# A change to a kernel

A Trainium2 kernel in Tile for eight cores. Each change is traced through the code before it is run; then its result is given, and at the end why.

## The inputs

From the reference program:

~~~python
kernel_name = 'mk_hybrid_d1_jaxref_r4_cc963f'
~~~

The reference program's inputs, by name, type and shape, before any split over the cores:

~~~text
L0_attn_a_x: bfloat16 [8, 512, 256]
L0_attn_a_w_qkv: bfloat16 [256, 768]
L0_attn_a_w_out: bfloat16 [256, 256]
L0_attn_a_pos_bias: bfloat16 [44, 16]
L0_attn_a_scale_embed: bfloat16 [44, 16]
L0_attn_a_if_gain: bfloat16 [16]
L0_attn_b_Wq: bfloat16 [256, 256]
L0_attn_b_bq: bfloat16 [256]
L0_attn_b_Wk: bfloat16 [256, 256]
L0_attn_b_bk: bfloat16 [256]
L0_attn_b_Wv: bfloat16 [256, 256]
L0_attn_b_bv: bfloat16 [256]
L0_attn_b_Wo: bfloat16 [256, 256]
L0_attn_b_bo: bfloat16 [256]
L0_ffn_enc_W: bfloat16 [256, 512]
L0_ffn_enc_b: bfloat16 [512]
L0_ffn_s2c_W: bfloat16 [512, 64]
L0_ffn_s2c_b: bfloat16 [64]
L0_ffn_rW1: bfloat16 [64, 64]
L0_ffn_rb1: bfloat16 [64]
L0_ffn_rW2: bfloat16 [64, 8]
L0_ffn_rb2: bfloat16 [8]
L0_ffn_We1: bfloat16 [8, 64, 256]
L0_ffn_be1: bfloat16 [8, 256]
L0_ffn_We2: bfloat16 [8, 256, 64]
L0_ffn_be2: bfloat16 [8, 64]
L0_ffn_c2s_W: bfloat16 [64, 512]
L0_ffn_c2s_b: bfloat16 [512]
L0_ffn_dec_W: bfloat16 [512, 256]
L0_ffn_dec_b: bfloat16 [256]
L0_ffn_ln_g: bfloat16 [256]
L0_ffn_ln_b: bfloat16 [256]
~~~

## The kernel

This version passes the check below. Lines that stand in the diff are not repeated here, as marked.

~~~python
import numpy as np
import ml_dtypes
import concourse.bass as bass
import concourse.tile as tile
from concourse import mybir
from concourse.kernels.custom_comms.mesh import tile_mesh_allgather_device
BF = mybir.dt.bfloat16
FH = mybir.dt.float16
F32 = mybir.dt.float32
ALU = mybir.AluOpType
ACTF = mybir.ActivationFunctionType
AX = mybir.AxisListType
NEG = -1e38
OFFS = list(range(41)) + [128, 96, 384]
EPS = 1e-5
PW = 424
def input_shard_spec():
    return {"L0_attn_a_x": (("core_a", "core_b", "hbm"), None, None)}
def V(ap, *dims):
    return bass.AP(ap.tensor, ap.offset, [list(ap.ap[0])] + [list(d) for d in dims])
def const_table():
    t = np.zeros((128, 1024), np.float32)
    p = np.arange(128)
    t[:, 0:128] = np.eye(128)
    t[:, 128:136] = (p[:, None] // 16) == np.arange(8)[None, :]
    t[:, 136:180] = np.where(p[:, None] < np.array(OFFS)[None, :], NEG, 0.0)
    t[:, 180:308] = np.where(np.arange(128)[None, :] > p[:, None], NEG, 0.0)
    t[:, 308:436] = np.where(np.arange(128)[None, :] < p[:, None], NEG, 0.0)
    for r in range(4):
        t[r, 436 + 128 * r:436 + 128 * r + 128] = 1.0
    return t[:, :948].astype(ml_dtypes.bfloat16)
# ... lines 32 to 47 stand in the diff
    def R(shape, tag, dt=BF, bufs=2):
# ... lines 49 to 140 stand in the diff
    qT = W([128, 2, 512], "qT", FH)
    kTe = W([128, 2, 608], "kTe", FH)
    kTo = W([128, 2, 610], "kTo", FH)
    dve.memset(xnT[:, :, 0:96], 0.0)
    dve.memset(kTe[:, :, 0:96], 0.0)
    dve.memset(kTo[:, :, 0:98], 0.0)
    prod = [W([128, 41, PW], "prod%d" % c, FH) for c in range(2)]
# ... lines 148 to 165 stand in the diff
    pe.transpose(ps[:, 0:44], serep[:].rearrange("p a b -> p (a b)"), ident[0:44, 0:44])
    seT = W([128, 44], "seT", F32)
    dve.tensor_scalar(seT[:], ps[:, 0:44], 0.25, 0.25, ALU.mult, ALU.add)
    Wj = W([128, 44, 8], "Wj", FH)
    bm = cst[:, 128:136]
    dve.tensor_tensor(Wj[:], V(seT[:], [1, 44], [0, 8]), V(bm, [0, 44], [1, 8]), ALU.mult)
    dve.tensor_copy(IB[0:16, :].rearrange("p (j h) -> p j h", h=16), V(ident[0:16, 0:16], [0, 44], [1, 16]))
# ... lines 173 to 213 stand in the diff
    fin = W([128, 4, 256], "fin")
    def ln_stats(src, eps):
        st = R([128, 6], "lnst", F32, 3)
        dve.bn_stats(st[:], src)
        mv = R([128, 2], "lnmv", F32, 3)
        dve.bn_aggr(mv[:], st[:])
        ve = R([128, 1], "lnve", F32, 3)
        pool.tensor_scalar(ve[:], mv[:, 1:2], eps, 1.0, ALU.add, ALU.mult)
        rs = R([128, 1], "lnrs", F32, 3)
        pool.tensor_tensor(rs[:], ve[:], mhalf[:], ALU.pow)
        return mv, rs
    def ln(src):
        mv, rs = ln_stats(src, EPS)
        xn = R([128, 256], "xn", FH, 3)
        dve.tensor_scalar(xn[:], src, mv[:, 0:1], rs[:], ALU.subtract, ALU.mult)
        return xn
    def transpose2(xn, dst):
        ps = small(FH)
        for k in range(2):
            pe.transpose(ps[:, 128 * k:128 * k + 128], xn[:, 128 * k:128 * k + 128], identh[:])
        act.copy(dst, ps[:, 0:256].rearrange("p (k t) -> p k t", k=2))
    def a_qkv(i):
        t0 = 128 * i
        xn = ln(xb[:, i, :])
        transpose2(xn, xnT[:, :, 96 + t0:96 + t0 + 128])
        xs = lambda k, a=0: xnT[:, k, 96 + t0 - a:96 + t0 - a + 128]
        ps = small()
        for m in range(4):
            for k in range(2):
                mm(ps[:, 128 * m:128 * m + 128], wqkv[:, k, 128 * m:128 * m + 128], xs(k), m == 0 and k == 0, k == 1)
        pv = ps[:].rearrange("p (m t) -> p m t", m=4)
        act.copy(qT[:, :, t0:t0 + 128], pv[:, 0:2, :])
        act.copy(kTe[:, :, 96 + t0:96 + t0 + 128], pv[:, 2:4, :])
        act.copy(kTo[:, :, 97 + t0:97 + t0 + 128], pv[:, 2:4, :])
        ps = small()
        for k in range(2):
            mm(ps[:, 0:256], xs(k), wqkv[:, k, 512:768], k == 0, k == 1)
        for k in range(2):
            mm(ps[:, 256:512], xs(k, 96), wqkv[:, k, 512:768], False, k == 1)
        act.copy(vaug[i][:, :, 0:16], ps[:, 0:256].rearrange("p (h d) -> p h d", d=16))
        act.copy(v96[i][:, :, 0:16], ps[:, 256:512].rearrange("p (h d) -> p h d", d=16))
    far_of = {0: [42], 1: [41, 42], 2: [41, 42], 3: [41, 42, 43]}
    farp = {}
    def a_prods(i):
        t0 = 128 * i
        p0 = 128 * (i % 3)
        for c in range(2):
            q = qT[:, c, t0:t0 + 128]
            for lo, hi, eng in ((0, 33, dve), (33, 41, pool)):
                for par in range(2):
                    js = [j for j in range(lo, hi) if j % 2 == par]
                    n, j0 = len(js), js[0]
                    o = V(prod[c][:, j0, p0:p0 + 1], [2 * PW, n], [1, 128])
                    if par == 0:
                        kk = kTe[:, c, 96 + t0 - j0:96 + t0 - j0 + 1]
                    else:
                        kk = kTo[:, c, 97 + t0 - j0:97 + t0 - j0 + 1]
                    eng.tensor_tensor(o, V(q, [0, n], [1, 128]), V(kk, [-2, n], [1, 128]), ALU.mult)
                    if i == 3:
                        o = V(prod[c][:, j0, 384:385], [2 * PW, n], [1, 40])
                        eng.tensor_tensor(o, V(q, [0, n], [1, 40]), V(kk, [-2, n], [1, 40]), ALU.mult)
        for jj in far_of[i]:
            fp = R([128, 2, 128], "farp%d" % jj, FH, 2)
            d = OFFS[jj]
            if jj == 42:
                kk = kTe[:, :, t0:t0 + 128]
            else:
                kk = kTe[:, :, 96 + t0 - d:96 + t0 - d + 128]
            pool.tensor_tensor(fp[:], qT[:, :, t0:t0 + 128], kk, ALU.mult)
            farp[(i, jj)] = fp
    farw = {}
    def a_tlayout(i):
        t0 = 128 * i
        p0 = 128 * (i % 3)
        J = 44 if i == 3 else 43
        ps = big()
        bmt = BM0 if i == 0 else pb
        mm(ps[:, 0:512], ident, bmt[:, 0:512], True, False)
        mm(ps[:, 512:16 * J], ident, bmt[:, 512:16 * J], True, False)
        for jj in list(range(41)) + far_of[i]:
            for c in range(2):
                l = prod[c][:, jj, p0:p0 + 128] if jj < 41 else farp[(i, jj)][:, c, :]
                mm(ps[:, jj * 16 + 8 * c:jj * 16 + 8 * c + 8], l, Wj[:, jj, :], False, True)
        nm = R([128, 16], "negm", BF, 2)
        dve.tensor_reduce(nm[:], V(ps[:], [1, 16], [16, J]), AX.X, ALU.max, negate=True)
        pt = small(BF)
        pe.transpose(pt[0:16, 0:128], nm[:], ident)
        act.copy(mT[0:16, t0:t0 + 128], pt[0:16, 0:128])
        fj = far_of[i]
        lo, n = fj[0], len(fj)
        ft = R([128, 3, 16], "ft", F32, 2)
        dve.tensor_tensor(ft[:, 0:n, :], V(ps[:, lo * 16:lo * 16 + 1], [16, n], [1, 16]), V(nm[:], [0, n], [1, 16]), ALU.add)
        fe = R([128, 3, 16], "fe", FH, 2)
        act.activation(fe[:, 0:n, :], ft[:, 0:n, :], ACTF.Exp)
        ws = []
        for a, jj in enumerate(fj):
            w = R([128, 16, 17], "farw%d" % jj, FH, 2)
            vv = v96[i] if jj == 42 else vaug[i - 1] if jj == 41 else vaug[0]
            pool.tensor_tensor(w[:], V(fe[:, a, :], [1, 16], [0, 17]), vv[:], ALU.mult)
            ws.append(w)
        farw[i] = ws
    def a_slayout(i):
        s0 = 128 * i
        p0 = 128 * (i % 3)
        ps = big()
        for b in range(2):
            js = range(0, 32) if b == 0 else range(32, 41)
            first = True
            for jj in js:
                for c in range(2):
                    mm(ps[:, jj * 16 + 8 * c:jj * 16 + 8 * c + 8], prod[c][:, jj, p0 + jj:p0 + jj + 128], Wj[:, jj, :], first, False)
                    first = False
        for jj in range(41):
            mm(ps[:, jj * 16:jj * 16 + 16], mT[:, s0 + jj:s0 + jj + 128], IB[:, jj * 16:jj * 16 + 16], False, True)
        P = R([128, 656], "Pa", FH, 2)
        act.activation(P[:], ps[:, 0:656], ACTF.Exp)
        d = dsh[i][:]
        sp.dma_start(out=bass.AP(d.tensor, d.offset, [[1168, 128], [1, 656]]), in_=P[:])
        for q in range(4):
# ... lines 333 to 339 stand in the diff
            mm(o[:, 17 * h:17 * h + 17], V(AT[i][:, h:h + 1], [16, 128]), vaug[i][:, h, :], False, i == 0)
        if i > 0:
            for h in range(16):
                mm(o[0:40, 17 * h:17 * h + 17], V(AT[i - 1][:, 2048 + h:2049 + h], [16, 40]), vaug[i - 1][:, h, :], False, True)
        ov = o[:, 0:272].rearrange("p (h d) -> p h d", d=17)
        rl = R([128, 16], "rl", F32, 2)
        dve.reciprocal(rl[:], ov[:, :, 16])
        pool.tensor_tensor(rl[:], rl[:], gainb[:], ALU.mult)
        on = R([128, 256], "on", FH, 2)
        dve.tensor_tensor(on[:].rearrange("p (h d) -> p h d", d=16), ov[:, :, 0:16], V(rl[:], [1, 16], [0, 16]), ALU.mult)
        oT = R([128, 2, 128], "oT", FH, 2)
        transpose2(on, oT[:])
        ps = small()
# ... lines 353 to 358 stand in the diff
        transpose2(xn, xt[:])
        ps = small()
        mm(ps[:], encb[:], blockones, True, False)
        for m in range(4):
            for k in range(2):
                mm(ps[:, 128 * m:128 * m + 128], encW[:, k, 128 * m:128 * m + 128], xt[:, k, :], False, k == 1)
        th = R([128, 4, 128], "th", FH, 2)
# ... lines 366 to 395 stand in the diff
        dve.tensor_copy(lg[:], ps[:, 0:8])
        m8 = R([128, 8], "m8", F32, 2)
        dve.max(m8[:], lg[:])
        nm = R([128, 1], "rnm", F32, 2)
        pool.tensor_scalar(nm[:], m8[:, 0:1], -1.0, 0.0, ALU.mult, ALU.add)
        ex = R([128, 8], "rex", F32, 2)
        act.activation(ex[:], lg[:], ACTF.Exp, bias=nm[:])
        gm = R([128, 8], "gm", F32, 2)
        gs = R([128, 1], "gs", F32, 2)
        dve.scalar_tensor_tensor(gm[:], lg[:], m8[:, 1:2], ex[:], ALU.is_ge, ALU.mult, accum_out=gs[:])
        gr = R([128, 1], "gr", F32, 2)
        dve.reciprocal(gr[:], gs[:])
        gates = R([128, 8], "gates", F32, 2)
# ... lines 409 to 420 stand in the diff
        for e in range(8):
            mm(ps[0:64, 0:128], ge[:, e, :], ident, e == 0, e == 7)
        of = R([64, 128], "of", FH, 2)
        act.copy(of[:], ps[0:64, 0:128])
        ps = small()
        mm(ps[:], c2sb[:], blockones, True, False)
        for m in range(4):
            mm(ps[:, 128 * m:128 * m + 128], c2sW[:, 128 * m:128 * m + 128], of[:], False, True)
        th2 = R([128, 4, 128], "th2", FH, 2)
        act.activation(th2[:].rearrange("p m t -> p (m t)"), ps[:], ACTF.Tanh, scale=0.5)
        ps = small()
        mm(ps[:, 0:256], ones[0:1, 0:128], drow_hi[:], True, False)
        mm(ps[:, 0:256], ones[0:1, 0:128], drow_lo[:], False, False)
        for k in range(4):
            mm(ps[:, 0:256], th2[:, k, :], decW[:, k, :], False, k == 3)
        dt_ = R([128, 256], "dth", F32, 2)
        act.activation(dt_[:], ps[:, 0:256], ACTF.Tanh, scale=0.25)
        mv, rs = ln_stats(dt_[:], 4 * EPS)
        xpb = R([128, 256], "xpb", F32, 2)
        pool.tensor_tensor(xpb[:], xin, lnb[:], ALU.add)
        u = R([128, 256], "lnu", F32, 2)
        dve.scalar_tensor_tensor(u[:], dt_[:], mv[:, 0:1], lng[:], ALU.subtract, ALU.mult)
        dve.scalar_tensor_tensor(xout, u[:], rs[:], xpb[:], ALU.mult, ALU.add)
    qTb = W([128, 4, 512], "qTb", FH)
# ... lines 445 to 452 stand in the diff
        xt = R([128, 2, 128], "fxT", FH, 2)
        transpose2(xn, xt[:])
        for n, dst, sc in (("q", qTb, 0.25), ("k", kTb, 1.0)):
            ps = small()
            wf = Wp[n][:].rearrange("p k h d -> p k (h d)")
            bf = brow[n][:].rearrange("p h d -> p (h d)")
            for g in range(4):
                o = ps[:, 128 * g:128 * g + 128]
                mm(o, bf[:, 128 * g:128 * g + 128], ones[0:1, 0:128], g == 0, False)
                for k in range(2):
                    mm(o, wf[:, k, 128 * g:128 * g + 128], xt[:, k, :], False, k == 1)
            act.activation(dst[:, :, t0:t0 + 128], ps[:].rearrange("p (g t) -> p g t", g=4), ACTF.Copy, scale=sc)
        ps = small()
        mm(ps[:, 0:256], ones[0:1, 0:128], Wn["v"][1][:], True, False)
        for k in range(2):
            mm(ps[:, 0:256], xt[:, k, :], Wn["v"][0][:, k, :], False, k == 1)
        act.copy(vb[i][:, :, 0:16], ps[:, 0:256].rearrange("p (h d) -> p h d", d=16))
# ... lines 470 to 523 stand in the diff
        dve.reciprocal(rl[:], ov[:, :, 16])
        on = R([128, 256], "on", FH, 2)
        dve.tensor_tensor(on[:].rearrange("p (h d) -> p h d", d=16), ov[:, :, 0:16], V(rl[:], [1, 16], [0, 16]), ALU.mult)
        oT = R([128, 2, 128], "oT", FH, 2)
        transpose2(on, oT[:])
        ps = small()
        mm(ps[:, 0:256], ones[0:1, 0:128], Wn["o"][1][:], True, False)
# ... lines 531 to 553 stand in the diff
        sp.dma_start(out=out[r, :, :].rearrange("(i p) c -> p i c", p=128), in_=every[:, r, :].rearrange("p (i c) -> p i c", i=4))
~~~

## The check

Each version is built for the chip and then run in the instruction-level simulator with its race detector on. The run must end, and the outputs must be finite and agree with the reference within bounds. A version can fail by a data race, a semaphore race, a deadlock, NaN or inf, wrong values, a read of memory that it has not written, or a refusal by the build. The simulator fills memory that was never written with NaN and refuses most reads of bytes that still belong to an earlier tile. Tile gives a tile its slot at its first write; tiles of one tag take their slots in the order in which the code first writes them, while other ready work may be reordered; a deadlock over slots is found when the kernel is built.

## Change 1, to the kernel above

~~~diff
--- before.py
+++ after.py
@@ -32,16 +32,19 @@
 def kernel(tc, ins, outs):
     nc = tc.nc
     out = outs[0]
-    ctab = nc.inline_tensor(const_table(), name="ctab")
+    tab = const_table()
+    ctab = nc.inline_tensor(np.ascontiguousarray(tab[:, :436]), name="ctab")
+    btab = nc.inline_tensor(np.ascontiguousarray(tab[0:4, 436:]), name="btab")
     with (
         tc.sbuf_pool(name="wp", bufs=1) as wp,
         tc.sbuf_pool(name="rot", bufs=2) as rp,
-        tc.psum_pool(name="big", bufs=3) as bigp,
-        tc.psum_pool(name="small", bufs=2) as smp,
+        tc.psum_pool(name="big", bufs=2) as bigp,
+        tc.psum_pool(name="acc", bufs=1) as accp,
+        tc.psum_pool(name="small", bufs=3) as smp,
         tc.tile_pool(name="dram", bufs=1, space=bass.MemoryType.DRAM) as dp,
     ):
-        body(tc, nc, ins, out, ctab, wp, rp, bigp, smp, dp)
-def body(tc, nc, ins, out, ctab, wp, rp, bigp, smp, dp):
+        body(tc, nc, ins, out, ctab, btab, wp, rp, bigp, accp, smp, dp)
+def body(tc, nc, ins, out, ctab, btab, wp, rp, bigp, accp, smp, dp):
     pe, dve, act, pool, sp = nc.tensor, nc.vector, nc.scalar, nc.gpsimd, nc.sync
     def W(shape, name, dt=BF, tag=None):
         return wp.tile(shape, dt, name=name, tag=tag or name)
@@ -49,92 +52,92 @@
         return rp.tile(shape, dt, name=tag, tag=tag, bufs=bufs)
     def big():
         return bigp.tile([128, 1024], F32, name="bigt", tag="bigt")
+    def acc():
+        return accp.tile([128, 512], F32, name="acct", tag="acct")
     def small(dt=F32):
         return smp.tile([128, 512 if dt == F32 else 1024], dt, name="smallt", tag="smallt")
     def mm(o, l, r, start, stop):
         pe.matmul(o, l, r, start=start, stop=stop, skip_group_check=True)
+    def row(name, n, dst, eng=sp):
+        d = ins[name]
+        d = d[tuple(slice(None) for _ in d.shape)]
+        eng.dma_start(out=dst, in_=bass.AP(d.tensor, d.offset, [[0, 1], [1, n]]))
     xb = W([128, 4, 256], "xb")
-    sp.dma_start(out=xb[:], in_=ins["L0_attn_a_x"][0, :, :].rearrange("(i p) c -> p i c", p=128))
-    cst = W([128, 948], "cst")
+    xin = ins["L0_attn_a_x"][0, :, :].rearrange("(i p) c -> p i c", p=128)
+    sp.dma_start(out=xb[:, 0, :], in_=xin[:, 0, :])
+    cst = W([128, 436], "cst")
     act.dma_start(out=cst[:], in_=ctab[:, :])
     wqkv = W([128, 2, 768], "wqkv")
     sp.dma_start(out=wqkv[:], in_=ins["L0_attn_a_w_qkv"][:, :].rearrange("(k p) c -> p k c", p=128))
     ident = cst[:, 0:128]
     se = W([44, 16], "se")
     act.dma_start(out=se[:], in_=ins["L0_attn_a_scale_embed"][:, :])
+    sp.dma_start(out=xb[:, 1:4, :], in_=xin[:, 1:4, :])
     pb = W([128, 704], "pb")
     pbd = ins["L0_attn_a_pos_bias"][:, :]
     act.dma_start(out=pb[:], in_=bass.AP(pbd.tensor, pbd.offset, [[0, 128], [1, 704]]))
     IB = W([17, 704], "IB")
-    act.dma_start(out=IB[16:17, :], in_=bass.AP(pbd.tensor, pbd.offset, [[0, 1], [1, 704]]))
+    sp.dma_start(out=IB[16:17, :], in_=bass.AP(pbd.tensor, pbd.offset, [[0, 1], [1, 704]]))
     gainb = W([128, 16], "gainb")
-    gd = ins["L0_attn_a_if_gain"]
-    gd = gd[:]
-    act.dma_start(out=gainb[:], in_=bass.AP(gd.tensor, gd.offset, [[0, 128], [1, 16]]))
+    gd = ins["L0_attn_a_if_gain"][:]
+    sp.dma_start(out=gainb[:], in_=bass.AP(gd.tensor, gd.offset, [[0, 128], [1, 16]]))
     wout = W([128, 2, 256], "wout")
     sp.dma_start(out=wout[:], in_=ins["L0_attn_a_w_out"][:, :].rearrange("(k p) c -> p k c", p=128))
+    AT = [W([128, 2688], "AT%d" % i, FH) for i in range(3)]
+    AT = AT + [AT[0]]
+    dsh = [dp.tile([128, 1168], FH, name="dsh%d" % i) for i in range(4)]
+    Wn = {}
+    for n in "qkvo":
+        Wn[n] = (W([128, 2, 256], "Wb" + n), W([1, 256], "bb" + n))
     encW = W([128, 2, 512], "encW")
-    sp.dma_start(out=encW[:], in_=ins["L0_ffn_enc_W"][:, :].rearrange("(k p) c -> p k c", p=128))
     s2cW = W([128, 4, 64], "s2cW")
-    act.dma_start(out=s2cW[:], in_=ins["L0_ffn_s2c_W"][:, :].rearrange("(k p) c -> p k c", p=128))
-    rW1 = W([64, 64], "rW1")
-    act.dma_start(out=rW1[:], in_=ins["L0_ffn_rW1"][:, :])
+    We1 = W([65, 8, 256], "We1")
+    rW1 = W([65, 64], "rW1")
     rW2 = W([65, 8], "rW2")
-    act.dma_start(out=rW2[0:64, :], in_=ins["L0_ffn_rW2"][:, :])
-    rb2 = ins["L0_ffn_rb2"][:]
-    act.dma_start(out=rW2[64:65, :], in_=bass.AP(rb2.tensor, rb2.offset, [[0, 1], [1, 8]]))
-    We1 = W([128, 4, 256], "We1")
-    sp.dma_start(out=We1[:], in_=ins["L0_ffn_We1"][:, :, :].rearrange("(p2 q) m h -> (q m) p2 h", q=2))
     We2 = W([128, 16, 64], "We2")
-    sp.dma_start(out=We2[:], in_=ins["L0_ffn_We2"][:, :, :].rearrange("e (k p) m -> p (e k) m", p=128))
     c2sW = W([64, 512], "c2sW")
-    sp.dma_start(out=c2sW[:], in_=ins["L0_ffn_c2s_W"][:, :])
     decW = W([128, 4, 256], "decW")
-    sp.dma_start(out=decW[:], in_=ins["L0_ffn_dec_W"][:, :].rearrange("(k p) c -> p k c", p=128))
     encb = W([4, 128], "encb")
-    act.dma_start(out=encb[:], in_=ins["L0_ffn_enc_b"][:].rearrange("(k p) -> k p", p=128))
     c2sb = W([4, 128], "c2sb")
-    act.dma_start(out=c2sb[:], in_=ins["L0_ffn_c2s_b"][:].rearrange("(k p) -> k p", p=128))
-    be1r = W([4, 2, 2, 128], "be1r")
-    b1 = ins["L0_ffn_be1"][:, :]
-    for half in range(2):
-        for par in range(2):
-            for pl in range(2):
-                e = 2 * (2 * half + pl) + par
-                act.dma_start(out=be1r[2 * pl:2 * pl + 2, half, par, :],
-                              in_=bass.AP(b1.tensor, b1.offset + e * 256, [[128, 2], [1, 128]]))
     be2r = W([1, 512], "be2r")
-    b2 = ins["L0_ffn_be2"][:, :]
-    act.dma_start(out=be2r[:], in_=bass.AP(b2.tensor, b2.offset, [[0, 1], [1, 512]]))
     decb = W([1, 256], "decb")
-    d0 = ins["L0_ffn_dec_b"][:]
-    act.dma_start(out=decb[:], in_=bass.AP(d0.tensor, d0.offset, [[0, 1], [1, 256]]))
-    colb = W([128, 2], "colb")
-    for nm, c in (("L0_ffn_s2c_b", 0), ("L0_ffn_rb1", 1)):
-        d = ins[nm][:]
-        with nc.allow_non_contiguous_dma(reason="tiny"):
-            for dup in range(2):
-                act.dma_start(out=colb[64 * dup:64 * dup + 64, c:c + 1], in_=bass.AP(d.tensor, d.offset, [[1, 64], [1, 1]]))
+    colb = W([64, 1], "colb")
+    blk = W([4, 512], "blk")
     lng = W([128, 256], "lng")
     lnb = W([128, 256], "lnb")
-    for nm, t in (("L0_ffn_ln_g", lng), ("L0_ffn_ln_b", lnb)):
-        d = ins[nm][:]
-        sp.dma_start(out=t[:], in_=bass.AP(d.tensor, d.offset, [[0, 128], [1, 256]]))
-    Wn = {}
-    for n in "qkvo":
-        t = W([128, 2, 256], "Wb" + n)
-        sp.dma_start(out=t[:], in_=ins["L0_attn_b_W" + n][:, :].rearrange("(k p) c -> p k c", p=128))
-        b = W([1, 256], "bb" + n)
-        d = ins["L0_attn_b_b" + n][:]
-        act.dma_start(out=b[:], in_=bass.AP(d.tensor, d.offset, [[0, 1], [1, 256]]))
-        Wn[n] = (t, b)
-    ones = W([128, 512], "ones")
-    dve.memset(ones[:], 1.0)
+    def late_loads():
+        sp.dma_start(out=encW[:], in_=ins["L0_ffn_enc_W"][:, :].rearrange("(k p) c -> p k c", p=128))
+        sp.dma_start(out=encb[:], in_=ins["L0_ffn_enc_b"][:].rearrange("(k p) -> k p", p=128))
+        sp.dma_start(out=blk[:], in_=btab[:, :])
+        sp.dma_start(out=s2cW[:], in_=ins["L0_ffn_s2c_W"][:, :].rearrange("(k p) c -> p k c", p=128))
+        d = ins["L0_ffn_s2c_b"][:]
+        with nc.allow_non_contiguous_dma(reason="tiny"):
+            sp.dma_start(out=colb[:], in_=bass.AP(d.tensor, d.offset, [[1, 64], [1, 1]]))
+        sp.dma_start(out=We1[0:64, :, :], in_=ins["L0_ffn_We1"][:, :, :].rearrange("e m h -> m e h"))
+        row("L0_ffn_be1", 2048, We1[64:65, :, :].rearrange("p e h -> p (e h)"))
+        sp.dma_start(out=rW1[0:64, :], in_=ins["L0_ffn_rW1"][:, :])
+        row("L0_ffn_rb1", 64, rW1[64:65, :])
+        sp.dma_start(out=rW2[0:64, :], in_=ins["L0_ffn_rW2"][:, :])
+        row("L0_ffn_rb2", 8, rW2[64:65, :])
+        sp.dma_start(out=We2[:], in_=ins["L0_ffn_We2"][:, :, :].rearrange("e (k p) m -> p (e k) m", p=128))
+        row("L0_ffn_be2", 512, be2r[:])
+        sp.dma_start(out=c2sW[:], in_=ins["L0_ffn_c2s_W"][:, :])
+        sp.dma_start(out=c2sb[:], in_=ins["L0_ffn_c2s_b"][:].rearrange("(k p) -> k p", p=128))
+        sp.dma_start(out=decW[:], in_=ins["L0_ffn_dec_W"][:, :].rearrange("(k p) c -> p k c", p=128))
+        row("L0_ffn_dec_b", 256, decb[:])
+        for nm, t in (("L0_ffn_ln_g", lng), ("L0_ffn_ln_b", lnb)):
+            d = ins[nm][:]
+            sp.dma_start(out=t[:], in_=bass.AP(d.tensor, d.offset, [[0, 128], [1, 256]]))
+        for n in "qkvo":
+            t, b = Wn[n]
+            sp.dma_start(out=t[:], in_=ins["L0_attn_b_W" + n][:, :].rearrange("(k p) c -> p k c", p=128))
+            row("L0_attn_b_b" + n, 256, b[:])
+    identh = W([128, 128], "identh", FH)
     mhalf = W([128, 1], "mhalf", F32)
     pool.memset(mhalf[:], -0.5)
-    identh = W([128, 128], "identh", FH)
     dve.tensor_copy(identh[:], ident)
-    blockones = cst[0:4, 436:948]
+    ones = W([128, 128], "ones")
+    blockones = blk[:]
     cmask = cst[:, 180:308]
     cmaskT = cst[:, 308:436]
     xnT = W([128, 2, 608], "xnT", FH)
@@ -148,18 +151,28 @@
     vaug = [W([128, 16, 17], "vaug%d" % i, FH) for i in range(4)]
     v96 = [W([128, 16, 17], "v96_%d" % i, FH) for i in range(4)]
     mT = W([17, 640], "mT")
-    AT = [W([128, 2688], "AT%d" % i, FH) for i in range(3)]
-    AT = AT + [AT[0]]
-    dsh = [dp.tile([128, 1168], FH, name="dsh%d" % i) for i in range(4)]
-    dve.memset(mT[:], 1.0)
-    dve.memset(mT[0:16, 512:640], NEG)
-    for i in range(4):
-        pool.memset(vaug[i][:, :, 16:17], 1.0)
-        pool.memset(v96[i][:, :, 16:17], 1.0)
-    for i in range(3):
-        pool.memset(AT[i][:].bitcast(F32), 0.0)
-    for i in range(4):
-        sp.dma_start(out=dsh[i][:], in_=AT[1][:, 0:1168])
+    cont = [W([65, 128], "cont%d" % i, FH) for i in range(3)]
+    rhid = [W([65, 128], "rhid%d" % i, FH) for i in range(2)]
+    nmps = [W([128, 4, 4, 32], "nmp%d" % i) for i in range(2)]
+    twos = W([1, 1], "twos")
+    def memsets_a():
+        dve.memset(mT[:], 1.0)
+        dve.memset(mT[0:16, 512:640], NEG)
+        for i in range(4):
+            pool.memset(vaug[i][:, :, 16:17], 1.0)
+            pool.memset(v96[i][:, :, 16:17], 1.0)
+        pool.memset(AT[0][:].bitcast(F32), 0.0)
+        for i in range(4):
+            sp.dma_start(out=dsh[i][:], in_=AT[0][:, 0:1168])
+    def memsets_b():
+        for i in range(1, 3):
+            pool.memset(AT[i][:].bitcast(F32), 0.0)
+        dve.memset(ones[:], 1.0)
+        dve.memset(twos[:], 2.0)
+        for t in cont + rhid:
+            pool.memset(t[64:65, :], 1.0)
+        for t in nmps:
+            pool.memset(t[:].bitcast(F32), 0.0)
     serep = W([44, 8, 16], "serep")
     dve.tensor_copy(serep[:], V(se[:], [0, 8], [1, 16]))
     ps = small(BF)
@@ -173,41 +186,36 @@
     BM0 = W([128, 704], "BM0")
     dve.tensor_tensor(BM0[:].rearrange("p (j h) -> p j h", h=16), pb[:].rearrange("p (j h) -> p j h", h=16),
                       V(cst[:, 136:180], [1, 44], [0, 16]), ALU.add)
-    s2cD = W([128, 4, 2, 64], "s2cD")
-    pool.tensor_copy(s2cD[:], V(s2cW[:], [64, 4], [0, 2], [1, 64]))
-    cb = W([128, 1], "cb", F32)
-    rb1 = W([128, 1], "rb1", F32)
-    dve.tensor_copy(rb1[:], colb[:, 1:2])
+    cb = W([64, 1], "cb", F32)
     def prep_ffn():
         ps = small()
         for k in range(4):
-            mm(ps[:, 0:1], s2cD[:, k, :, :].rearrange("p a b -> p (a b)"), ones[:, 0:1], k == 0, k == 3)
-        dve.tensor_scalar(cb[:], ps[:, 0:1], 0.5, colb[:, 0:1], ALU.mult, ALU.add)
+            mm(ps[0:64, 0:1], s2cW[:, k, :], ones[:, 0:1], k == 0, k == 3)
+        dve.tensor_scalar(cb[:], ps[0:64, 0:1], 0.5, colb[:, 0:1], ALU.mult, ALU.add)
         ps = small()
         for k in range(4):
             mm(ps[0:1, 0:256], ones[:, 0:1], decW[:, k, :], k == 0, False)
         mm(ps[0:1, 0:256], twos[0:1, 0:1], decb[:], False, True)
         dve.tensor_copy(drow_hi[:], ps[0:1, 0:256])
         dve.tensor_tensor(drow_lo[:], ps[0:1, 0:256], drow_hi[:], ALU.subtract)
-    twos = W([1, 1], "twos")
-    dve.memset(twos[:], 2.0)
     drow_hi = W([1, 256], "drow_hi")
     drow_lo = W([1, 256], "drow_lo")
-    Wp = {}
-    brow = {}
-    for n in "qk":
-        t = W([128, 2, 16, 32], "Wp" + n)
-        pool.memset(t[:].bitcast(F32), 0.0)
-        src = Wn[n][0][:].rearrange("p k (h d) -> p k h d", d=16)
-        for k in range(2):
-            pool.tensor_copy(t[:, k, :, 0:16], src[:, k, :, :])
-        Wp[n] = t
-        r = W([1, 16, 32], "br" + n)
-        pool.memset(r[:], 0.0)
-        pool.tensor_copy(r[:, :, 0:16], Wn[n][1][:].rearrange("p (h d) -> p h d", d=16))
-        if n == "k":
-            pool.memset(r[:, :, 16:17], 1.0)
-        brow[n] = r
+    Wp = {n: W([128, 2, 16, 32], "Wp" + n) for n in "qk"}
+    brow = {n: W([1, 16, 32], "br" + n) for n in "qk"}
+    def prep_b():
+        for n in "qk":
+            t = Wp[n]
+            pool.memset(t[:].bitcast(F32), 0.0)
+            src = Wn[n][0][:].rearrange("p k (h d) -> p k h d", d=16)
+            for k in range(2):
+                pool.tensor_copy(t[:, k, :, 0:16], src[:, k, :, :])
+            r = brow[n]
+            pool.memset(r[:], 0.0)
+            pool.tensor_copy(r[:, :, 0:16], Wn[n][1][:].rearrange("p (h d) -> p h d", d=16))
+            if n == "k":
+                pool.memset(r[:, :, 16:17], 1.0)
+        for i in range(4):
+            pool.memset(vb[i][:, :, 16:17], 1.0)
     x1 = [W([128, 256], "x1_%d" % i, F32) for i in range(4)]
     x2 = [W([128, 256], "x2_%d" % i, F32) for i in range(4)]
     x3 = [W([128, 256], "x3_%d" % i, F32, tag="x1_%d" % i) for i in range(4)]
@@ -333,7 +341,7 @@
             sp.dma_start(out=AT[i][32 * q:32 * q + 32, 512 * q:512 * q + 1152],
                          in_=bass.AP(d.tensor, d.offset + 32 * q * 1168, [[1152, 32], [1, 1152]]))
     def a_out(i):
-        o = small()
+        o = acc()
         for a, w in enumerate(farw[i]):
             mm(o[:, 0:272], ident, w[:].rearrange("p h d -> p (h d)"), a == 0, False)
         for h in range(16):
@@ -353,6 +361,7 @@
         for k in range(2):
             mm(ps[:, 0:256], oT[:, k, :], wout[:, k, :], k == 0, k == 1)
         dve.tensor_tensor(x1[i][:], ps[:, 0:256], xb[:, i, :], ALU.add)
+    nf = [0]
     def ffn(xin, xout):
         xn = ln(xin)
         xt = R([128, 2, 128], "fxT", FH, 2)
@@ -366,30 +375,27 @@
         act.activation(th[:].rearrange("p m t -> p (m t)"), ps[:], ACTF.Tanh, scale=0.5)
         ps = small()
         for k in range(4):
-            mm(ps[:, 0:128], s2cD[:, k, :, :].rearrange("p a b -> p (a b)"), th[:, k, :], k == 0, k == 3)
-        cont = R([128, 128], "cont", FH, 2)
-        dve.tensor_scalar(cont[:], ps[:, 0:128], 0.5, cb[:], ALU.mult, ALU.add)
+            mm(ps[0:64, 0:128], s2cW[:, k, :], th[:, k, :], k == 0, k == 3)
+        ct = cont[nf[0] % 3]
+        rh = rhid[nf[0] % 2]
+        nf[0] += 1
+        dve.tensor_scalar(ct[0:64, :], ps[0:64, 0:128], 0.5, cb[:], ALU.mult, ALU.add)
+        ps = small()
+        mm(ps[0:64, 0:128], rW1[:], ct[:], True, True)
+        act.activation(rh[0:64, :], ps[0:64, 0:128], ACTF.Tanh)
         hs = []
-        for half in range(2):
-            bt = big()
-            for par in range(2):
-                mm(bt[:, 512 * par:512 * par + 512], be1r[:, half, par, :], blockones, True, False)
-            for pl in range(2):
-                for mt in range(2):
-                    for par in range(2):
-                        c0 = 512 * par + 128 * (2 * pl + mt)
-                        mm(bt[:, c0:c0 + 128], We1[64 * par:64 * par + 64, 2 * half + pl, 128 * mt:128 * mt + 128],
-                           cont[64 * par:64 * par + 64, :], False, True)
-            h = R([128, 2, 4, 128], "hexp", FH, 3)
-            hf = h[:].rearrange("p a b t -> p (a b t)")
-            act.activation(hf[:, 0:512], bt[:, 0:512], ACTF.Relu)
-            dve.tensor_scalar(hf[:, 512:1024], bt[:, 512:1024], 0.0, None, ALU.max)
+        for b in range(4):
+            bt = small()
+            for a in range(4):
+                e, mt = 2 * b + a // 2, a % 2
+                mm(bt[:, 128 * a:128 * a + 128], We1[:, e, 128 * mt:128 * mt + 128], ct[:], a == 0, a == 3)
+            h = R([128, 4, 128], "hexp", FH, 6)
+            hf = h[:].rearrange("p a t -> p (a t)")
+            if b % 2 == 0:
+                act.activation(hf, bt[:], ACTF.Relu)
+            else:
+                dve.tensor_scalar(hf, bt[:], 0.0, None, ALU.max)
             hs.append(h)
-        ps = small()
-        mm(ps[0:64, 0:128], rW1[:], cont[0:64, :], True, True)
-        rh = R([65, 128], "rh", FH, 2)
-        pool.memset(rh[64:65, :], 1.0)
-        act.activation(rh[0:64, :], ps[0:64, 0:128], ACTF.Tanh, bias=rb1[0:64, :])
         ps = small()
         mm(ps[:, 0:8], rh[:], rW2[:], True, True)
         lg = R([128, 8], "lg", F32, 2)
@@ -409,12 +415,9 @@
         dve.tensor_scalar(gates[:], gm[:], gr[:], None, ALU.mult)
         eo = small()
         mm(eo[:], ones[0:1, 0:128], be2r[:], True, False)
-        for half in range(2):
-            for par in range(2):
-                for pl in range(2):
-                    e = 2 * (2 * half + pl) + par
-                    for mt in range(2):
-                        mm(eo[:, 64 * e:64 * e + 64], hs[half][:, par, 2 * pl + mt, :], We2[:, 2 * e + mt, :], False, mt == 1)
+        for e in range(8):
+            for mt in range(2):
+                mm(eo[:, 64 * e:64 * e + 64], hs[e // 2][:, 2 * (e % 2) + mt, :], We2[:, 2 * e + mt, :], False, mt == 1)
         ge = R([128, 8, 64], "ge", FH, 2)
         dve.tensor_tensor(ge[:], eo[:].rearrange("p (e m) -> p e m", e=8), V(gates[:], [1, 8], [0, 64]), ALU.mult)
         ps = small()
@@ -445,8 +448,6 @@
     kTb = W([128, 4, 512], "kTb", FH)
     qaug = W([128, 4, 512], "qaug", FH)
     vb = [W([128, 16, 17], "vb%d" % i, FH) for i in range(4)]
-    for i in range(4):
-        pool.memset(vb[i][:, :, 16:17], 1.0)
     def b_qkv(i):
         t0 = 128 * i
         xn = ln(x2[i][:])
@@ -470,54 +471,58 @@
     def b_attn(i):
         t0 = 128 * i
         L = t0 + 128
-        nmp = R([128, 4, 4, 32], "nmp", BF, 2)
-        pool.memset(nmp[:].bitcast(F32), 0.0)
-        per = {0: 4, 1: 4, 2: 2, 3: 2}[i]
-        perb = max(1, 512 // L)
-        for r in range(4):
-            for g0 in range(0, 4, per):
-                bt = big()
-                pos = [512 * ((g - g0) // perb) + L * ((g - g0) % perb) for g in range(g0, g0 + per)]
-                for a, g in enumerate(range(g0, g0 + per)):
-                    first = pos[a] % 512 == 0
-                    if first:
-                        nb = min(perb, per)
-                        for b in range(nb):
-                            mm(bt[:, pos[a] + L * b + t0:pos[a] + L * b + t0 + 128], ident, cmask, b == 0, False)
-                for a, g in enumerate(range(g0, g0 + per)):
-                    mm(bt[:, pos[a]:pos[a] + L], qTb[32 * r:32 * r + 32, g, t0:t0 + 128],
+        nmp = nmps[i % 2]
+        pitch = L if i < 2 else 512
+        if i == 0:
+            units = [((g0, g0 + 1), (0, 1, 2, 3)) for g0 in (0, 2)]
+        elif i == 1:
+            units = [((g,), (0, 1, 2, 3)) for g in range(4)]
+        else:
+            units = [((g,), (r0, r0 + 1)) for g in range(4) for r0 in (0, 2)]
+        def masked(bt, n, mask):
+            per = 512 // pitch
+            for b in range(0, n, per):
+                mm(V(bt[:, b * pitch + t0:b * pitch + t0 + 1], [pitch, per], [1, 128]), ident, V(mask, [0, per], [1, 128]), True, False)
+        for gs, rs in units:
+            bt = big()
+            n = len(gs) * len(rs)
+            masked(bt, n, cmask)
+            for a, g in enumerate(gs):
+                for b, r in enumerate(rs):
+                    c0 = pitch * (b * len(gs) + a)
+                    mm(bt[:, c0:c0 + L], qTb[32 * r:32 * r + 32, g, t0:t0 + 128],
                        kTb[32 * r:32 * r + 32, g, 0:L], False, True)
-                if perb > 1 and L * perb == 512:
-                    src = V(bt[:], [L, per], [1, L])
-                else:
-                    src = V(bt[:], [512, per], [1, L])
-                dve.tensor_reduce(nmp[:, g0:g0 + per, r, 16], src, AX.X, ALU.max, negate=True)
+            if len(gs) == 2:
+                src = V(bt[:], [2 * pitch, 4], [pitch, 2], [1, L])
+                dst = V(nmp[:, gs[0], 0, 16:17], [32, 4], [128, 2])
+            else:
+                src = V(bt[:], [pitch, n], [1, L])
+                dst = V(nmp[:, gs[0], rs[0], 16:17], [32, n])
+            dve.tensor_reduce(dst, src, AX.X, ALU.max, negate=True)
         ps = small()
         for g in range(4):
             mm(ps[:, 128 * g:128 * g + 128], nmp[:, g, :, :].rearrange("p r d -> p (r d)"), ident, g == 0, True)
         dve.tensor_tensor(qaug[:, :, t0:t0 + 128], ps[:].rearrange("p (g t) -> p g t", g=4), qTb[:, :, t0:t0 + 128], ALU.add)
-        o = small()
+        o = acc()
         ofirst = True
-        for r in range(4):
-            for g0 in range(0, 4, per):
-                bt = big()
-                pos = [512 * ((g - g0) // perb) + L * ((g - g0) % perb) for g in range(g0, g0 + per)]
-                for a, g in enumerate(range(g0, g0 + per)):
-                    if pos[a] % 512 == 0:
-                        for b in range(min(perb, per)):
-                            mm(bt[:, pos[a] + L * b + t0:pos[a] + L * b + t0 + 128], ident, cmaskT, b == 0, False)
-                for a, g in enumerate(range(g0, g0 + per)):
-                    for j in range(i + 1):
-                        mm(bt[:, pos[a] + 128 * j:pos[a] + 128 * j + 128], kTb[32 * r:32 * r + 32, g, 128 * j:128 * j + 128],
+        for gs, rs in units:
+            bt = big()
+            n = len(gs) * len(rs)
+            masked(bt, n, cmaskT)
+            for a, g in enumerate(gs):
+                for j in range(i + 1):
+                    for b, r in enumerate(rs):
+                        c0 = pitch * (b * len(gs) + a) + 128 * j
+                        mm(bt[:, c0:c0 + 128], kTb[32 * r:32 * r + 32, g, 128 * j:128 * j + 128],
                            qaug[32 * r:32 * r + 32, g, t0:t0 + 128], False, True)
-                st = L if perb > 1 and L * perb == 512 else 512
-                Pt = R([128, 1024], "Pb", FH, 3)
-                P = Pt[:, 0:per * L].rearrange("p (a l) -> p a l", a=per)
-                act.activation(P, V(bt[:], [st, per], [1, L]), ACTF.Exp)
-                for a, g in enumerate(range(g0, g0 + per)):
+            Pt = R([128, 1024], "Pb", FH, 3)
+            P = Pt[:, 0:n * L].rearrange("p (a l) -> p a l", a=n)
+            act.activation(P, V(bt[:], [pitch, n], [1, L]), ACTF.Exp)
+            for a, g in enumerate(gs):
+                for b, r in enumerate(rs):
                     h = 4 * g + r
                     for j in range(i + 1):
-                        mm(o[:, 17 * h:17 * h + 17], P[:, a, 128 * j:128 * j + 128], vb[j][:, h, :], ofirst, j == i)
+                        mm(o[:, 17 * h:17 * h + 17], P[:, b * len(gs) + a, 128 * j:128 * j + 128], vb[j][:, h, :], ofirst, j == i)
                         ofirst = False
         ov = o[:, 0:272].rearrange("p (h d) -> p h d", d=17)
         rl = R([128, 16], "rl", F32, 2)
@@ -531,23 +536,51 @@
         for k in range(2):
             mm(ps[:, 0:256], oT[:, k, :], Wn["o"][0][:, k, :], False, k == 1)
         dve.tensor_tensor(x3[i][:], ps[:, 0:256], x2[i][:], ALU.add)
-    for i in range(4):
-        a_qkv(i)
+    def f1(i):
+        ffn(x1[i][:], x2[i][:])
+    def f2(i):
+        ffn(x3[i][:], fin[:, i, :])
+    a_qkv(0)
+    memsets_a()
+    late_loads()
+    a_qkv(1)
+    a_prods(0)
+    a_tlayout(0)
+    memsets_b()
+    a_qkv(2)
+    a_prods(1)
+    a_tlayout(1)
+    a_slayout(0)
+    a_out(0)
+    a_qkv(3)
     prep_ffn()
-    for i in range(4):
-        a_prods(i)
-        a_tlayout(i)
-        if i > 0:
-            a_slayout(i - 1)
-            a_out(i - 1)
+    prep_b()
+    a_prods(2)
+    a_tlayout(2)
+    a_slayout(1)
+    a_out(1)
+    f1(0)
+    a_prods(3)
+    a_tlayout(3)
+    a_slayout(2)
+    a_out(2)
+    f1(1)
+    b_qkv(0)
     a_slayout(3)
     a_out(3)
-    for i in range(4):
-        ffn(x1[i][:], x2[i][:])
-        b_qkv(i)
-    for i in range(4):
-        b_attn(i)
-        ffn(x3[i][:], fin[:, i, :])
+    b_attn(0)
+    f1(2)
+    b_qkv(1)
+    f2(0)
+    b_attn(1)
+    f1(3)
+    b_qkv(2)
+    f2(1)
+    b_attn(2)
+    b_qkv(3)
+    f2(2)
+    b_attn(3)
+    f2(3)
     every = W([128, 8, 1024], "every", tag="prod0")
     tile_mesh_allgather_device(tc, every[:], fin[:].rearrange("p i c -> p (i c)"), "R p f -> S p R f", replica_groups=[list(range(8))])
     for r in range(8):
~~~

### Trace

1. The hunks, in order.
   - Kernel head: the constant table is split into `ctab` (436 columns) and `btab` (4×512). PSUM pools become big 2×2 banks, acc 1 bank, small 3 banks.
   - Loads: `xb` arrives in two pieces. Weights move into `late_loads` on `sp`. `We1` becomes [65,8,256] and `rW1` [65,64], with bias rows. `ones` shrinks to 128 columns.
   - Memsets are grouped into `memsets_a` and `memsets_b`. `cont`, `rhid` and `nmps` become fixed tiles. `dsh` is zeroed from `AT[0]`.
   - `s2cD` is dropped, `cb` is [64,1], and `prep_b` wraps the padding of the q/k weights.
   - `a_out` takes its accumulator from `acc()`.
   - `ffn`: the experts run with K=65 into four small tiles, and `hexp` has 6 buffers.
   - `b_attn`: new `units`, `pitch`, `masked`; row groups r share one `bt`.
   - Main order: the phases are interleaved.

2. PSUM: 2×4 KiB + 2 KiB + 3×2 KiB = 16 KiB, exactly 8 banks. Could slots deadlock? In `a_out`, `transpose2` and the projection take small tiles, which are evacuated at once. `b_attn` holds acc and cycles big. `ffn` holds `eo` plus one further small tile. `hexp` needs 4 of 6. No holder waits for a later tile of its own tag.

3. Tables and first writes. `cst[:, 308:436]` ends at the new width, and `blk` is 4×512 from `tab[0:4, 436:]`. `ones` and `twos` are set in `memsets_b`, before `prep_ffn`; the printed uses need at most 128 columns. `late_loads` precedes `prep_ffn`, `prep_b` and every `f1`. `nmps`, `cont[64:65]` and `rhid[64:65]` are set before `f1(0)`. `vb` column 16 is set in `prep_b`, before `b_qkv(0)`. These close.

4. Does moving `memsets_a` after `a_qkv(0)` lose V data? The memset touches column 16 and `a_qkv` writes columns 0:16, so nothing is lost. `mT` is filled before `a_tlayout(0)` writes it. `AT[0]` is zeroed before `dsh` is copied from it and before `a_slayout(0)` writes it. `AT[1]` and `AT[2]` are zeroed in `memsets_b`, before slayout 1 and 2. `AT[3]` is `AT[0]`, last read by `a_out(1)`, which precedes `a_slayout(3)`.

5. The `prod` ring. `a_slayout(0)` reads columns 0..167, from prods 0 and 1. `a_slayout(1)` reads 128..295, from prods 1 and 2. `a_slayout(2)` reads 256..423; columns 384..423 come from prods(3). Prods(3) overwrites 0..127 after slayout(0). `a_slayout(3)` reads 0..167; the last 40 are old finite values under the NEG columns of `mT`. `farw` has 2 buffers: `farw42` for i=2 comes after `a_out(0)`. `x3[i]` takes the slot of `x1[i]` after `f1(i)` in every case: x3[0] after f1(0), x3[3] after f1(3). This closes.

6. Experts. For b=0: e=0,0,1,1 and mt=0,1,0,1 at columns 0,128,256,384. For b=3: e=6,6,7,7. The reader takes `hs[e // 2][:, 2 * (e % 2) + mt, :]`, which for e=7, mt=1 is hs[3] block 3, as written. Row 64 of `We1` holds be1 (8×256=2048) against the ones row of `ct`. Only a==0 has start, and later blocks find clear bits and overwrite. `rb1` is folded into `rW1` the same way. The values agree.

7. `b_attn` arithmetic. For i=0, pitch 128: `masked` writes b=0 and b=4, four 128-column blocks each, one start per bank. For i=1, pitch 256: b=0,2 at columns 128+256b. For i=2,3, pitch 512: one per bank. Unmasked columns have clear bits, so they overwrite; masked ones add. Reduction for i=0: source strides 256 over r and 128 over g match `c0 = pitch * (b * len(gs) + a)`; the destination strides 32 and 128 match `nmp`'s r and g. `P[:, b * len(gs) + a, ...]` and h=4g+r match too. The values are right if every write lands.

8. Does every write land safely? The operands are `qTb[32 * r:32 * r + 32, ...]` and `kTb[32 * r:32 * r + 32, ...]`: K=32 at start partition 32r, so r selects the row tile of the array.
   - Before: r was the outer loop and each `bt` held one r only, so no bank saw two 32-row tiles.
   - After, i=0, unit (0,1): a=0 gives c0=0,256,512,768 for r=0,1,2,3. Bank 0 receives r=0 then r=1 back to back; bank 1 receives r=2 then r=3.
   - After, i=1: c0=256b, so r=0 and r=1 both go to bank 0, 256 columns each.
   - After, i=2,3: c0=512b, so the two rows of a pair go to different banks.

9. Is anything ordering r=0 before r=1 in bank 0? Both are TensorE instructions, with no semaphore and no full-height matmul between them. The Trainium skill, on TensorE, says matmuls in distinct row groups run concurrently, starting about 4 ns apart. Its PSUM page says different row tiles may not access one bank at the same time, that software must order them, and that such writes into one bank × quadrant raise the collision error from 4 fp32 columns up. Here there are 128 or 256 columns and all four quadrants (M=128). In-order start and end does not separate them. Tile gives two TensorE instructions of one tensor queue order only, which is not enough across row tiles. So this is a conflict, repeated in the second phase, where i=0 again runs r=0,1 into bank 0 for each a.

10. Could the passing code show this is tolerated? Its `We1[64 * par:...]` pairs went to `512 * par`, separate banks. Its bias with K=4 into bank 1 is followed by a par=0 matmul on rows 0..63, which overlaps the bias's rows, before the par=1 write. Matmuls with one-row or 4-row biases share row group 0 with their successors. So no adjacent pair there puts disjoint row tiles into one bank. The suspicion stays open.

11. Remaining places. The K=65 matmuls start at row 0, so nothing is disjoint. `colb`, `cb` and `ct[0:64]` share partitions 0..63. The memsets at partition 64 start on a quadrant boundary. The space changes are small: `We1` +2 KiB, against `s2cD`, `ones` and `cst` shrinking.

12. Ranking. Shapes, values, slots and first writes close. The one fault found is that of steps 8 and 9, first met in `b_attn(0)`: two row tiles write one PSUM bank with nothing ordering them, on every schedule. What remains uncertain is whether the check reports such a pair of TensorE writes; if it does not, the values come out right. The forecast is a PSUM bank conflict in `b_attn(0)`.

Verdict before the run: it fails with a data race (chance of passing: 42 in 100).

### Result

The version failed with a data race.

~~~text
concourse.bass_interp.WorkerRaceCondition: Worker process crashed during simulation: 1 (exit code 1), 2 (exit code 1), 3 (exit code 1), 4 (exit code 1), 5 (exit code 1), 6 (exit code 1), 7 (exit code 1), 8 (exit code 1)
Worker 1 raised bass_rust.PsumBankConflict: PSUM bank conflict (core 0): PE WRITE(bigt_1942) and the earlier PE WRITE(bigt_1942) both use PSUM bank 0, partitions 0-31, and nothing orders them: the earlier instruction is PE instruction #2440 and engine PE is only synchronized with PE instructions through #2428. PSUM collision: two Tensor Engine matmuls from different row tiles (stationary operands at SBUF partitions 0 and 32, tiling mode 32x128) write the same PSUM bank quadrant (partitions 0-127 and 0-127) without ordering. The PE array runs different row tiles of one tiling mode concurrently; [cut]
Prior Instruction I-1945 :  PE Matmult wait:S[Activation_88]>=60 out=[dt.float32@bigt_1942_set:[[1024, 128], [1, 128]]] in=[dt.float16@kTb_222_set:[[2048, 32], [1, 128]], dt.float16@qTb_221_set:[[2048, 32], [1, 128]]] start_tensor_calc=False stop_tensor_calc=True tile_size=(32, 128) tile_position=(0, 0) ldweights=False  layer=timed_kernel
Current Instruction I-1946 :  PE Matmult out=[dt.float32@bigt_1942_set+256:[[1024, 128], [1, 128]]] in=[dt.float16@kTb_222_set+65536:[[2048, 32], [1, 128]], dt.float16@qTb_221_set+65536:[[2048, 32], [1, 128]]] start_tensor_calc=False stop_tensor_calc=True tile_size=(32, 128) tile_position=(32, 0) ldweights=False  layer=timed_kernel
Prior Instruction Traceback:
File "kernel.py", line 46, in kernel
body(tc, nc, ins, out, ctab, btab, wp, rp, bigp, accp, smp, dp)
File "kernel.py", line 571, in body
b_attn(0)
File "kernel.py", line 493, in b_attn
mm(bt[:, c0:c0 + L], qTb[32 * r:32 * r + 32, g, t0:t0 + 128],
~~~

## Trying a fix

Steps 8 and 9 found this. I-1945 is r=0 at column 0 of bigt_1942, I-1946 is r=1 at +256: tile positions (0, 0) and (32, 0), both bank 0. The `units` for i=0 and i=1 set it off; each bank must serve one r.

~~~diff
--- before.py
+++ after.py
@@ -475,7 +475,7 @@
         pitch = L if i < 2 else 512
         if i == 0:
-            units = [((g0, g0 + 1), (0, 1, 2, 3)) for g0 in (0, 2)]
+            units = [((0, 1, 2, 3), (r0, r0 + 1)) for r0 in (0, 2)]
         elif i == 1:
-            units = [((g,), (0, 1, 2, 3)) for g in range(4)]
+            units = [((g0, g0 + 1), (r0, r0 + 1)) for g0 in (0, 2) for r0 in (0, 2)]
         else:
             units = [((g,), (r0, r0 + 1)) for g in range(4) for r0 in (0, 2)]
@@ -493,7 +493,7 @@
                     mm(bt[:, c0:c0 + L], qTb[32 * r:32 * r + 32, g, t0:t0 + 128],
                        kTb[32 * r:32 * r + 32, g, 0:L], False, True)
-            if len(gs) == 2:
-                src = V(bt[:], [2 * pitch, 4], [pitch, 2], [1, L])
-                dst = V(nmp[:, gs[0], 0, 16:17], [32, 4], [128, 2])
+            if len(gs) > 1:
+                src = V(bt[:], [len(gs) * pitch, len(rs)], [pitch, len(gs)], [1, L])
+                dst = V(nmp[:, gs[0], rs[0], 16:17], [32, len(rs)], [128, len(gs)])
             else:
                 src = V(bt[:], [pitch, n], [1, L])
~~~

Now `len(gs) * pitch` is 512 for every i, so `c0` puts the first r of a unit in bank 0 and the second in bank 1, in both phases. A slot's next r waits for its reader. Block counts stay 8, 4 and 2, and `masked`, `P` and `h` follow unchanged; the reduction strides are 512 and `pitch`. The new risk is small; later phases never reached by the failing run could still hide a fault. Chance of passing: 88 in 100.

The patched version passed the check.

The run confirms that one r per bank removes the reported conflict and that the new strides give values within bounds; the patched version was not run on a chip. The patch cures the fault and adds no wait. It gives up only the four-r units of i=0 and i=1: two r still share each `bt`, and the unit counts stay 2 and 4. The i=1 layout never failed in a run of its own. The printed lines show no other place to mend.

## Why change 1 failed

The rule is on the Trainium skill's PSUM page: different row tiles may not write one PSUM bank at once, and software has to order them. Before the change `for r in range(4)` stood outermost, so a `bt` held one r. The new `units` put all four r of i=0 and i=1 into one `bt`, two to a bank, with no matmul or wait between their writes that orders them. The fault is not the simulator's alone: that page reports error 1004 on trn2 for such writes of at least 4 fp32 columns (this kernel: not run).

The trace in hindsight. The forecast was right. Step 8 decided it: its list "c0=0,256,512,768 for r=0,1,2,3" is the layout that the message reports. Step 9 supplied the rule that queue order is not enough across row tiles. Step 12 left open "whether the check reports such a pair of TensorE writes"; the result settles that it does, at the first such pair of `b_attn(0)`. The conflict that step 8 lists for i=1 was not reached by the failing run; the patched version moves it apart too, as two blocks of 256 columns fill a bank. No second fault showed.

To carry over. When a change packs matmuls whose stationary operands start at different 32-partition offsets into one PSUM tile, compute the bank and quadrant of each output and require that different row tiles of one tiling mode in flight together fall in different banks or quadrants, since TensorE queue order does not separate them.
